# A change to a kernel

A Trainium2 kernel in raw Bass. Each change is traced through the code before it is run; then its result is given, and at the end why.

## The inputs

The reference program's inputs, by name, type and shape:

~~~text
x: float32 [128, 32, 512]
ctx_1024: float32 [128, 257, 512]
L0_xattn_Wq: float32 [512, 512]
L0_xattn_Wk: float32 [512, 512]
L0_xattn_Wv: float32 [512, 512]
L0_xattn_Wcq: float32 [512, 512]
L0_xattn_Wck: float32 [512, 512]
L0_xattn_Wcv: float32 [512, 512]
L0_xattn_gamma: float32 [512]
L0_xattn_beta: float32 [512]
L0_xattn_W1: float32 [512, 512]
L0_xattn_b1: float32 [512]
L0_attn_W_attn: float32 [512, 1536]
L0_attn_W_proj: float32 [512, 512]
L0_ffn_index_b: int32 [1024]
L0_ffn_index_t: int32 [1024]
L0_ffn_sw1: float32 [256, 512]
L0_ffn_sb1: float32 [256]
L0_ffn_sw2: float32 [256, 512]
L0_ffn_sb2: float32 [256]
L0_ffn_sw3: float32 [512, 256]
L0_ffn_sb3: float32 [512]
L0_ffn_s_ln_g: float32 [256]
L0_ffn_s_ln_b: float32 [256]
L0_ffn_sg_w: float32 [1, 512]
L0_ffn_sg_b: float32 [1]
L0_ffn_eg_w: float32 [8, 512]
L0_ffn_eg_b: float32 [8]
L0_ffn_exp_bias: float32 [8]
L0_ffn_ew1: float32 [8, 256, 512]
L0_ffn_eb1: float32 [8, 256]
L0_ffn_ew2: float32 [8, 256, 512]
L0_ffn_eb2: float32 [8, 256]
L0_ffn_ew3: float32 [8, 512, 256]
L0_ffn_eb3: float32 [8, 512]
L0_ffn_sel_ln_g: float32 [256]
L0_ffn_sel_ln_b: float32 [256]
~~~

## The kernel

This version passes the check below. Parts that the changes do not touch are left out, as marked.

~~~python
from contextlib import ExitStack
import numpy as np
import concourse.bass as bass
from concourse import mybir
F32 = mybir.dt.float32
BF16 = mybir.dt.bfloat16
F16 = mybir.dt.float16
I32 = mybir.dt.int32
ALU = mybir.AluOpType
ACT = mybir.ActivationFunctionType
AX = mybir.AxisListType
P = 128
B, T, D = 128, 32, 512
S = 257
G = P // T
TILES = B // G
C = D // P
SC = (S - 1) // P
NH = 16
HD = D // NH
HPC = P // HD
# ... lines 22 to 29 left out
HSCALE = float(HD) ** -0.5
SLOTN = 3
SLOTS = tuple(range(SLOTN))
# ... lines 33 to 36 left out
PK_WQ, PK_WV, PK_WCQ, PK_W1, PK_AFFINE, PK_WATTN, PK_W12, PK_WCV, PK_W3, PK_WPROJ, PK_Z = 0, 8, 9, 11, 12, 13, 16, 17, 18, 19, 20
NPEAK = 21
PLAIN_TOP = 1 << (D.bit_length() // 2)
SCALED_TOP = 14
EXPONENT = 0x7F800000
SELF_TOP = 18
FIRST = {
    "pe": [(3, "turn_z"), (3, "ffn_out"), (1, "set_13"), (3, "ffn_out_l"), (0, "set_01"), (2, "project_q_l"),
        (1, "turn_pc"), (0, "set_02"), (0, "set_03"), (2, "project_k_l"), (2, "project_v"), (0, "turn_xn"),
        (0, "set_04"), (0, "set_05"), (0, "set_06"), (1, "context_mix"), (2, "head_scores"), (2, "project_v_l"),
        (0, "set_07"), (0, "project_self"), (2, "set_22"), (3, "set_23"), (0, "project_self_l"), (1, "turn_w"),
        (0, "value_self"), (1, "context_out"), (0, "set_08"), (1, "context_out_l"), (2, "head_mix"),
        (0, "self_scores"), (0, "set_09"), (0, "value_self_l"), (0, "set_10"), (2, "project_out"),
        (2, "project_out_l"), (1, "turn_h2"), (0, "self_mix"), (0, "set_11"), (1, "hidden"),
        (1, "hidden_l"), (0, "turn_h"), (2, "turn_x2n"), (0, "project_query"), (0, "project_query_l"), (2, "ffn_in"),
        (1, "set_21"), (2, "ffn_in_l"), (0, "context_scores"), (1, "turn_x1n"), (1, "project_k"), (1, "project_q"),
        (0, "set_12")],
    "dve": [(3, "z_norm"), (3, "ffn_out"), (1, "set_14"), (0, "xn_moments"), (0, "set_01"), (0, "turn_xn"),
        (0, "set_02"), (0, "set_03"), (0, "set_04"), (1, "set_14b"), (1, "set_15"),
        (1, "context_mix"), (2, "head_scores"), (1, "context_total"), (1, "set_16"), (1, "context_scaled"),
        (0, "set_05"), (2, "head_total"), (2, "head_weights"), (1, "set_17"), (0, "set_06"), (0, "project_self"),
        (0, "set_07"), (1, "set_18"), (1, "context_out"), (0, "self_scores"), (0, "set_08"), (1, "context_norm"),
        (2, "project_out"), (1, "set_19"), (0, "turn_p"), (0, "self_mix"), (3, "set_23"), (0, "self_norm"), (0, "set_09"),
        (2, "x2_norm"), (1, "hidden"), (0, "set_10"), (0, "set_11"), (0, "set_12"), (0, "set_13"), (1, "out_norm"),
        (1, "x1_norm"), (1, "set_20"), (2, "ffn_in"), (2, "set_22"), (2, "silu"), (1, "set_21"),
# ... lines 62 to 70 stand in the diff
    "pool": [(2, "set_2"), (3, "turn_z"), (3, "x2_bias"), (0, "xn_moments"), (1, "set_1"), (0, "turn_xn"), (2, "head_scores"),
        (1, "turn_w"), (2, "head_mix"), (1, "context_out"), (1, "turn_h2"), (2, "project_out"), (0, "self_mix"),
        (0, "turn_h"), (1, "hidden"), (2, "turn_x2n"), (1, "out_norm"), (1, "turn_x1n"), (2, "silu")],
}
ORDER = {
    "pe": [(2, "project_q"), (3, "turn_z"), (2, "project_k_l"), (3, "ffn_out"), (3, "ffn_out_l"), (1, "turn_pc"),
        (2, "project_q_l"), (1, "context_mix"), (2, "head_scores"), (0, "turn_xn"), (2, "project_v"),
        (0, "project_self"), (0, "project_self_l"), (1, "turn_w"), (2, "project_v_l"), (1, "context_out"),
        (0, "self_scores"), (1, "context_out_l"), (0, "value_self"), (0, "value_self_l"), (2, "head_mix"), (0, "self_mix"), (2, "project_out"), (1, "turn_h2"), (2, "project_out_l"), (1, "hidden"),
        (1, "hidden_l"), (0, "turn_h"), (2, "turn_x2n"), (0, "project_query"), (0, "project_query_l"), (2, "ffn_in"),
        (0, "context_scores"), (2, "ffn_in_l"), (1, "turn_x1n"), (1, "project_k")],
    "dve": [(3, "z_norm"), (3, "ffn_out"), (0, "xn_moments"), (1, "context_total"), (0, "turn_xn"),
        (2, "head_scores"), (1, "context_mix"), (1, "context_scaled"), (2, "head_total"), (0, "project_self"),
        (2, "head_weights"), (0, "self_scores"), (1, "context_out"), (1, "context_norm"), (0, "turn_p"), (0, "self_mix"),
# ... lines 85 to 93 stand in the diff
        (1, "context_out"), (2, "head_mix"), (0, "self_mix"), (1, "turn_h2"), (2, "project_out"), (0, "turn_h"),
        (1, "hidden"), (2, "turn_x2n"), (1, "out_norm"), (1, "turn_x1n")],
}
LAST = {
    "pe": [(2, "project_q"), (3, "e_in4"), (3, "turn_z"), (2, "project_k_l"), (3, "ffn_out"), (3, "ffn_out_l"),
        (1, "turn_pc"), (2, "project_q_l"), (2, "e_zt1"), (1, "context_mix"), (2, "head_scores"), (2, "e_in3"),
        (0, "turn_xn"), (2, "project_v"), (2, "project_v_l"), (1, "turn_w"), (2, "e_out1"), (0, "project_self"),
        (1, "e_turn"), (0, "project_self_l"), (1, "e_logits"), (0, "value_self"), (1, "e_in0"), (0, "self_scores"),
        (2, "e_zt2"), (1, "context_out"), (1, "context_out_l"), (0, "value_self_l"), (2, "head_mix"),
        (1, "e_in1"), (0, "self_mix"), (2, "e_out2"), (2, "project_out"), (2, "project_out_l"), (1, "e_zt0"),
        (2, "e_zt3"), (2, "e_out3"), (1, "turn_h2"), (1, "hidden"), (0, "turn_h"), (1, "hidden_l"), (1, "e_in2"),
        (0, "project_query"), (2, "turn_x2n"), (1, "e_out0"), (0, "project_query_l"), (0, "context_scores"),
        (2, "ffn_in"), (2, "ffn_in_l"), (1, "turn_x1n"), (1, "project_k")],
    "dve": [(3, "e_zn3"), (2, "e_zn0"), (2, "context_norm"), (2, "e_bias1"), (3, "project_out"), (2, "e_z1"),
        (1, "self_norm"), (3, "x2_norm"), (2, "hidden"), (2, "out_norm"), (2, "x1_norm"), (3, "ffn_in"),
        (1, "context_scores"), (3, "silu"), (3, "z_norm"), (3, "e_total"), (2, "e_zn1"), (2, "e_bias2"),
        (3, "ffn_out"), (0, "xn_moments"), (2, "e_z2"), (0, "turn_xn"), (1, "context_mix"),
        (1, "context_total"), (1, "context_scaled"), (1, "e_moments"), (1, "e_norm"), (2, "head_scores"),
        (1, "e_gate_a"), (2, "e_zn2"), (2, "head_total"), (0, "project_self"), (1, "e_gate_b"), (2, "head_weights"),
        (1, "e_gate_c"), (1, "e_bias0"), (2, "e_bias3"), (0, "self_scores"), (2, "e_z3"), (1, "e_z0"),
        (1, "context_out"), (0, "turn_p"), (0, "self_mix")],
# ... lines 115 to 123 stand in the diff
        (2, "e_zn2"), (1, "turn_w"), (2, "head_scores"), (1, "e_zn0"), (2, "head_mix"), (2, "e_zn3"),
# ... lines 125 to 133 stand in the diff
def run_pipeline(key, work):
    done = dict.fromkeys(work, 0)
    for n in range(TILES + 5):
        table = FIRST if n < FIRST_ROUNDS else LAST if n >= TILES + LAST_FROM else ORDER
        for lag, name in LOADS if key == "sp" else table[key]:
            while name in work and done[name] <= min(n - lag, TILES - 1):
                tile = done[name]
                done[name] += 1
                work[name](tile % SLOTN, tile // SLOTN, tile)
    assert key == "sp" or all(done[name] == TILES for lag, name in LAST[key]), done
def build(nc, a):
    ctx = ExitStack()
    with ctx:
        def sem(name):
            return ctx.enter_context(nc.semaphore(name))
        def sems(name):
            return [sem(f"{name}{s}") for s in SLOTS]
        def sb(stack, name, shape, dt=F32):
            return stack.enter_context(nc.sbuf_tensor(name, shape, dt))
        def slots(stack, name, shape, dt=F32):
            return [sb(stack, f"{name}{s}", shape, dt) for s in SLOTS]
        ps_t = [ctx.enter_context(nc.psum_tensor(f"ps_t{s}", [P, 512], F32)) for s in SLOTS]
        ps_a = [ctx.enter_context(nc.psum_tensor(f"ps_a{s}", [P, 512], F32)) for s in SLOTS]
        ps_v = ctx.enter_context(nc.psum_tensor("ps_v", [P, 512], F32))
        ps_e = ctx.enter_context(nc.psum_tensor("ps_e", [P, 512], F32))
# ... lines 159 to 173 left out
        consts_ready = sem("consts_ready")
        stats_seen = sem("stats_seen")
        at = ExitStack()
        with at:
            HALF = 7 * C * D + 16
# ... lines 179 to 184 left out
            ctx_t = of_arena(3 * C * D, C * G * S).rearrange("p (c g k) -> p c g k", c=C, g=G)
            ctx_n = of_arena(3 * C * D + C * G * S, G * SC * D).rearrange("p (g c d) -> p g c d", g=G, c=SC)
            wcv, w1 = [parts_at(HALF + n * C * D, D) for n in range(2)]
            wattn = parts_at(HALF + 2 * C * D, 3 * D)
            kbd = of_arena(HALF + 5 * C * D + 16, C * G * HPC * T).rearrange("p (h c g k) -> p h c g k", c=C, g=G, h=HPC)
            pbd = of_arena(HALF + 6 * C * D + 16, NH * G * T).rearrange("p (g h q) -> p g h q", h=NH, g=G)
# ... lines 191 to 199 left out
            mask_head = sb(at, "mask_head", [P, T])
            decay = sb(at, "decay", [P, T])
# ... lines 202 to 208 left out
            iota_t = sb(at, "iota_t", [P, T])
# ... lines 210 to 227 left out
            def lined(name, at_row, shape, dt=F32):
                mine = last_slot[:, at_row * D:(at_row + 1) * D]
                if dt != F32:
                    mine = mine.bitcast(dt)[:, 0:D] if name == "act_h" else mine.bitcast(dt)[:, D:2 * D]
                if len(shape) == 3:
                    mine = mine.rearrange("p (c r) -> p c r", c=shape[1])
                return [sb(at, f"{name}{s}", shape, dt) for s in SLOTS[:-1]] + [mine]
# ... lines 235 to 237 left out
            rows3 = lined("rows3", 3, [P, D])
# ... lines 239 to 261 left out
            scored = sems("scored")
# ... lines 263 to 268 left out
            k_done, k_out, k_ready = sems("k_done"), sem("k_out"), sem("k_ready")
            heads_shifted = sems("heads_shifted")
            decayed, heads_turned = sems("decayed"), sem("heads_turned")
            pbd_ready, y_done = sem("pbd_ready"), sems("y_done")
# ... lines 273 to 289 left out
            wq_t = chunked(kbd[:].rearrange("p h c g k -> p (h c g k)"))
            wk_t = chunked(pbd[:].rearrange("p g h q -> p (g h q)"))
# ... lines 292 to 300 left out
            hot_b = rows3[1][:].bitcast(BF16)[:, 0:MC * B].rearrange("p (c b) -> p c b", c=MC)
            hot_t = p_t[1][:].bitcast(BF16)[:, 0:MC * T].rearrange("p (c t) -> p c t", c=MC)
            PRODUCT_BANKS = ((ps_a[1], ps_t[1], ps_a[2], ps_t[2]), (ps_v, ps_t[2], ps_a[2], ps_v))
            FINAL = TILES - 1
            s_last, r_last = FINAL % SLOTN, FINAL // SLOTN
            s_a, s_b = (FINAL - 2) % SLOTN, (FINAL - 1) % SLOTN
            r_a, r_b = (FINAL - 2) // SLOTN, (FINAL - 1) // SLOTN
# ... lines 308 to 319 left out
            u, gate = [rows2[s_a], rows3[s_a]], flat_rows(act_h[s_a]).bitcast(F32)
# ... lines 321 to 366 left out
            def _(sp):
# ... lines 368 to 371 left out
                def set_first(s, r, tile):
# ... lines 373 to 387 left out
                def set_rest(s, r, tile):
# ... lines 389 to 397 left out
                def load_x(s, r, tile):
                    if tile == 1:
                        return
                    sp.wait_ge(x_used[s], r + 1)
                    if tile == SLOTN - 1:
                        sp.wait_ge(low_made, LOW_Q)
                    sp.dma_start(x_in[s][:], a["x"][FINAL - tile]).then_inc(x_loaded[s], 16)
                def load_ctx_t(s, r, tile):
                    if tile:
                        sp.wait_ge(scored[(s - 1) % SLOTN], 3 * (r - (s == 0)) + 2)
                    else:
                        sp.wait_ge(product_done, 2 * C)
                    sp.dma_start(ctx_t[:], a["ctx_t"][FINAL - tile]).then_inc(ctx_t_loaded, 16)
                def load_ctx_n(s, r, tile):
                    if tile:
                        sp.wait_ge(v_done[(s - 1) % SLOTN], 3 * (r - (s == 0)) + 2)
                    else:
                        sp.wait_ge(low_made, LOW_W1)
                    sp.dma_start(ctx_n[:], a["ctx_n"][FINAL - tile]).then_inc(ctx_n_loaded, 16)
                    if tile:
                        sp.wait_ge(v_ready[(s - 1) % SLOTN], 4 * (r - (s == 0)) + 2)
                    sp.dma_start(ctx_last[:], a["ctx_last"][FINAL - tile].unsqueeze(1).to_broadcast([G, T, D])).then_inc(ctx_n_loaded, 16)
                def store_x2(s, r, tile):
                    sp.wait_ge(x2_ready[s], r + 1)
                    sp.dma_start(a["x2"][FINAL - tile], rows3[s][:]).then_inc(x2_stored[s], 16)
# ... lines 423 to 448 stand in the diff
                def load_expert_out(e):
                    sp.dma_start(of_arena(HALF * (e // EH) + EW3[e % EH], OUT).rearrange("p (c n) -> p c n", c=HC),
                                 a["ew3"][:, e]).then_inc(part_loaded[(1, 1, 2, 2, 3, 3, 3, 3)[e]], 16)
                def load_expert_bias(e, landed):
                    sp.dma_start(of_arena(HALF * (e // EH) + EB12[e % EH], 2 * H),
                                 a["eb12"][e].partition_broadcast(P)).then_inc(landed, 16)
                def e_rows(s, r, tile):
                    if tile == FINAL:
                        sp.wait_ge(x_used[s_a], r_a + 2)
                        sp.wait_ge(x2_stored[0], 32)
                        sp.dma_start(x2[:], a["x2"][FINAL]).then_inc(e_x2_loaded, 16)
                        sp.wait_ge(turned[s_a], 7 * (r_a + 1))
                        sp.wait_ge(out_stored[0], 32)
                        sp.dma_start(old[:], a["out"][FINAL]).then_inc(e_old_loaded, 16)
                def e_first(s, r, tile):
                    if tile == FINAL:
                        sp.wait_ge(q_done[s], 3 * r + 2)
                        sp.wait_ge(v_done[s], 3 * r + 1)
                        sp.dma_start(wg, a["wg"]).then_inc(small_loaded, 16)
                        for dst, name in ((bg, "bg"), (ebias, "ebias"), (falling, "falling")):
                            sp.dma_start(dst, a[name].partition_broadcast(P)).then_inc(small_loaded, 16)
                        for e in (0, 1, 2):
                            load_expert(e)
                def e_second(s, r, tile):
                    if tile == FINAL:
                        sp.wait_ge(scored[s], 3 * r + 2)
# ... lines 475 to 477 left out
                def e_third(s, r, tile):
# ... lines 479 to 487 left out
                def e_fourth(s, r, tile):
# ... lines 489 to 491 left out
                def e_fifth(s, r, tile):
                    if tile == FINAL:
                        sp.wait_ge(rows_done[s], 6 * r + 3)
                        load_expert(5)
                        sp.wait_ge(x_used[s], r + 2)
                        sp.dma_start(eb3, a["eb3"]).then_inc(bias_loaded, 16)
                def e_sixth(s, r, tile):
                    if tile == FINAL:
                        sp.wait_ge(scored[s], 3 * r + 3)
                        load_expert_out(6)
                        load_expert_out(7)
                        sp.wait_ge(v_done[s], 3 * r + 3)
                        load_expert(6)
                        load_expert(7)
                        load_expert_out(4)
                        load_expert_out(5)
                        sp.wait_ge(y_done[s], r + 1)
                        for e in range(EH, NE):
                            load_expert_bias(e, bias_loaded)
                def load_old(i):
                    sp.dma_start(old_next[:], a["out"][bass.ds(tile_of(sp, i), 1)].rearrange("a p d -> (a p) d")
                                 ).then_inc(e_old_loaded, 16)
                sp.sem_inc(e_out_stored, 16)
                for s in SLOTS:
                    sp.sem_inc(x2_stored[s], 16)
                    sp.sem_inc(out_stored[s], 16)
# ... lines 518 to 524 stand in the diff
                    sp.wait_ge(out_stored[s], 16 * (1 + len(range(s, TILES, SLOTN))))
                count = passes_to_do(sp)
                with sp.Fori(0, count) as i:
                    tile = tile_of(sp, i)
                    sp.wait_ge(x2_copied, i + 1)
                    sp.sem_inc(stats_seen, 1)
                    load_old(i + 1)
                    sp.wait_ge(e_old_loaded, 16 * i + 32)
                    sp.sem_inc(stats_seen, 1)
                    sp.wait_ge(e_out_ready, i + 1)
                    sp.sem_inc(stats_seen, 1)
                    sp.dma_start(a["out"][bass.ds(tile, 1)].rearrange("a p d -> (a p) d"), o).then_inc(e_out_stored, 16)
                    sp.wait_ge(e_out_stored, 16 * i + 32)
                    sp.sem_inc(stats_seen, 1)
                    sp.wait_ge(e_x2_loaded, 16 * i + 32)
                    sp.sem_inc(stats_seen, 1)
                sp.wait_ge(small_loaded, 16 * 4)
                sp.wait_ge(bias_loaded, 16 * (1 + EH))
                for q in range(4):
                    sp.wait_ge(part_loaded[q], PART_COUNTS[q])
            @block.gpsimd
            def _(pool):
                nc.gpsimd.memset(mhalf[:], -0.5).then_inc(consts_ready, 1)
                nc.gpsimd.memset(ones_wide[:], 1.0).then_inc(consts_ready, 1)
                nc.gpsimd.memset(ones[:], 1.0).then_inc(consts_ready, 1)
                nc.gpsimd.memset(flags[:, 1:3], 0.0)
                nc.gpsimd.memset(flags[:, 0:1], 1.0)
                nc.gpsimd.memset(flags[:, 3:4], 1.0)
                pool.wait_ge(consts_ready, 3)
                def set_1(s, r, tile):
                    if tile == 0:
                        pool.wait_ge(low_made, LOW_WCV)
                        nc.gpsimd.memset(kbd[:], 0.0).then_inc(consts_ready, 1)
                def set_2(s, r, tile):
                    if tile == 0:
                        pool.wait_ge(low_made, LOW_V)
                        nc.gpsimd.memset(pbd[:], 0.0).then_inc(consts_ready, 1)
# ... lines 562 to 566 left out
                def remainder(n, width=D):
                    def unit(s, r, tile):
                        pool.wait_ge(act_h_ready[s], 8 * r + n)
                        pool.wait_ge(act_t_ready[s], 8 * r + n)
                        chunks = slice(0, width // P)
# ... lines 572 to 574 left out
                def head_scores(s, r, tile):
# ... lines 576 to 578 left out
                    nc.gpsimd.tensor_tensor(rows3[s][:].rearrange("p (h k) -> p h k", k=T),
                                            rows1[s][:].rearrange("p (h k) -> p h k", k=T),
                                            decay[:].unsqueeze(1).to_broadcast([P, NH, T]), ALU.mult
                                            ).then_inc(decayed[s], 1)
                def x2_bias(s, r, tile):
# ... lines 584 to 587 left out
                    nc.gpsimd.tensor_tensor(rows3[s][:], rows3[s][:], b3[:], ALU.add).then_inc(x2_biased, 1)
# ... lines 589 to 594 left out
                run_pipeline("pool", {
                    "xn_moments": inverse_std(1), "self_mix": inverse_std(2), "context_out": inverse_std(3),
                    "hidden": inverse_std(4), "out_norm": inverse_std(5), "project_out": inverse_std(6),
                    "silu": inverse_std(7), "turn_xn": remainder(1), "turn_h": remainder(2), "turn_w": remainder(3),
                    "turn_h2": remainder(4), "turn_x1n": remainder(5), "head_mix": remainder(6), "turn_x2n": remainder(7),
                    "turn_z": remainder(8, H),
                    "head_scores": head_scores, "x2_bias": x2_bias, "set_1": set_1, "set_2": set_2,
# ... lines 602 to 633 left out
            def _(act):
# ... lines 635 to 701 left out
                def context_sum(s, r, tile):
# ... lines 703 to 708 left out
                def turn_w(s, r, tile):
                    act.wait_ge(turned[s], 7 * r + 3)
                    nc.scalar.copy(flat_rows(act_h[s]), ps_t[s][:]).then_inc(act_h_ready[s], 1)
                def turn_w_t(s, r, tile):
                    act.wait_ge(turned[s], 7 * r + 3)
                    nc.scalar.copy(flat_rows(act_t[s]), ps_t[s][:]).then_inc(act_t_ready[s], 1)
                def project_self(s, r, tile):
                    act.wait_ge(q_done[s], 3 * r + 1)
                    nc.scalar.activation(q_h[s], ps_a[s][:], ACT.Copy, scale=2.0 ** -SELF_TOP).then_inc(q_ready[s], 1)
                def value_self(s, r, tile):
                    act.wait_ge(v_done[s], 3 * r + 1)
                    nc.scalar.activation(v_n[s][:], ps_t[s][:], ACT.Copy, scale=unscale[:, K_WV:K_WV + 1]
                                         ).then_inc(v_ready[s], 1)
                def self_scores(s, r, tile):
                    act.wait_ge(ntop_ready[s], 2 * r + 1)
                    nc.scalar.activation(p_n[s][:, 0:P], rows3[s][:, 0:P], ACT.Exp, bias=ntop[s][:],
                                         accum_out=total[s][:, 0:1]).then_inc(p_ready[s], 1)
                def project_query(s, r, tile):
                    act.wait_ge(q_done[s], 3 * r + 2)
                    nc.scalar.activation(q_t[s][:].rearrange("p c r -> p (c r)"), ps_t[s][:], ACT.Copy,
                                         scale=unscale[:, K_WCQK:K_WCQK + 1]).then_inc(q_ready[s], 1)
                def context_scores(s, r, tile):
                    act.wait_ge(ntop_ready[s], 2 * r + 2)
                    nc.scalar.activation(p_n[s][:, 0:S], ps_a[s][:, 0:S], ACT.Exp, bias=ntop[s][:],
                                         accum_out=total[s][:, 0:1]).then_inc(p_ready[s], 1)
# ... lines 734 to 739 stand in the diff
                                         ).then_inc(k_out, 1)
                def project_q(s, r, tile):
                    act.wait_ge(q_done[s], 3 * r + 3)
                    nc.scalar.activation(q_t[s][:].rearrange("p c r -> p (c r)"), ps_t[s][:], ACT.Copy,
                                         scale=unscale[:, K_WATTN:K_WATTN + 1]).then_inc(q_ready[s], 1)
                def project_v(s, r, tile):
                    act.wait_ge(v_done[s], 3 * r + 3)
                    nc.scalar.activation(v_n[s][:], ps_v[:], ACT.Copy, scale=unscale[:, K_WATTN:K_WATTN + 1]
                                         ).then_inc(v_ready[s], 1)
                def head_scores(s, r, tile):
                    act.wait_ge(heads_shifted[s], r + 1)
                    nc.scalar.activation(rows1[s][:], rows3[s][:], ACT.Exp, scale=HSCALE).then_inc(p_ready[s], 1)
                def head_mix(s, r, tile):
                    act.wait_ge(y_done[s], r + 1)
                    nc.scalar.activation(act_h[s][:].rearrange("p c r -> p (c r)"), ps_t[s][:], ACT.Copy,
                                         scale=scale[:, K_Y:K_Y + 1]).then_inc(act_h_ready[s], 1)
                def head_mix_t(s, r, tile):
                    act.wait_ge(y_done[s], r + 1)
                    nc.scalar.activation(act_t[s][:].rearrange("p c r -> p (c r)"), ps_t[s][:], ACT.Copy,
                                         scale=scale[:, K_Y:K_Y + 1]).then_inc(act_t_ready[s], 1)
                def ffn_in(s, r, tile):
                    act.wait_ge(u_ready[s], r + 1)
                    nc.scalar.activation(v_n[s][:, 0:H], rows2[s][:, 0:H], ACT.Tanh, scale=0.5).then_inc(gate_ready[s], 1)
                def e_turn(s, r, tile):
                    if tile == FINAL:
                        act.wait_ge(act_l_ready[s_a], 8 * (r_a + 1))
                        act.wait_ge(xn_turned, 1)
                        nc.scalar.copy(flat_rows(e_xn_t), ps_t[s_a][:]).then_inc(xn_t_ready, 1)
                def e_scores(s, r, tile):
                    if tile == FINAL:
                        act.wait_ge(tanh_input, 1)
                        nc.scalar.activation(scores[:], logits[:], ACT.Tanh, scale=0.5).then_inc(tanh_ready, 1)
                def e_shares(s, r, tile):
                    if tile == FINAL:
                        act.wait_ge(tanh_input, 2)
                        nc.scalar.activation(one[:, 3:4], one[:, 2:3], ACT.Tanh, scale=0.5).then_inc(tanh_ready, 1)
                def e_gate(k):
                    def unit(s, r, tile):
                        if tile == FINAL:
                            act.wait_ge(e_u_ready, k + 1)
                            nc.scalar.activation(gate, u[k % 2][:, 0:H], ACT.Tanh, scale=0.5).then_inc(e_gate_ready, 1)
                    return unit
                def e_zt(k):
                    def unit(s, r, tile):
                        if tile == FINAL:
                            act.wait_ge(e_z_turned, k + 1)
                            nc.scalar.copy(z_t.rearrange("p c r -> p (c r)"), ps_e[:, 0:H]).then_inc(e_z_t_ready, 1)
                    return unit
                run_pipeline("act", {
                    "turn_xn": high(1, ps_t, K_PLAIN), "turn_xn_t": whole(1, ps_t, K_PLAIN),
                    "turn_h": high(2, ps_a, K_AFFINE), "turn_h_t": whole(2, ps_a, K_AFFINE),
                    "turn_h2": high(4, ps_t, K_AFFINE), "turn_h2_t": whole(4, ps_t, K_AFFINE),
# ... lines 792 to 797 stand in the diff
                    "ffn_in": ffn_in, "set_1": set_1, "set_2": set_2, "set_3": set_3, "set_4": half_product(0),
                    "set_5": half_product(1), "set_6": half_product(2), "set_7": half_product(3), "set_8": set_8,
                    "set_9": set_9, "set_wcv": half_weight(wcv_f, wcv[:, 0], K_WCV), "set_w12": half_weight(w12_f, w12[:, 0], K_W12), "set_w3": half_weight(w3_f, w3[:, 0], K_W3),
                    "set_wproj": half_weight(wproj_f, wproj[:, 0], K_WPROJ), "set_wk": half_heads(wattn_f[1], D),
                    "set_wq": half_heads(wattn_f[0], 0), "set_wv": half_heads(wattn_f[2], 2 * D),
                    "e_turn": e_turn, "e_scores": e_scores, "e_shares": e_shares,
                    **{f"e_gate{k}": e_gate(k) for k in range(EH)}, **{f"e_zt{k}": e_zt(k) for k in range(EH)}})
                for q in SLOTS:
                    act.wait_ge(x2_stored[q], 16 * (1 + len(range(q, TILES, SLOTN))))
                act.wait_ge(x_used[s_b], r_b + 2)
                act.sem_inc(x2_copied, 1)
                count = passes_to_do(act)
                with act.Fori(0, count) as i:
                    def gated(k):
                        act.wait_ge(e_u_ready, EH * (i + 1) + k + 1)
                        nc.scalar.activation(gates[k % 2], u[k % 2][:, 0:H], ACT.Tanh, scale=0.5).then_inc(e_gate_ready, 1)
                    def scaled(k):
                        act.wait_ge(z_normed, EH * i + k + 1)
                        nc.scalar.activation(zs[k % 2], zs[k % 2], ACT.Copy, scale=mine_coef[:, k:k + 1]
                                             ).then_inc(e_z_ready, 1)
                    def z_t_out(k):
                        act.wait_ge(e_z_turned, EH * (i + 1) + k + 1)
                        nc.scalar.copy(z_ts[k % 2].rearrange("p c r -> p (c r)"), z_banks[k % 2][:, 0:H]
                                       ).then_inc(e_z_t_ready, 1)
                    gated(0)
                    act.wait_ge(x2_copied, i + 1)
# ... lines 824 to 852 left out
            def _(dve):
# ... lines 854 to 883 left out
                def powers(group, rows):
                    here = slice(*GROUPS[group])
# ... lines 886 to 916 left out
                def set_03(s, r, tile):
                    if tile == 0:
                        dve.wait_ge(idx_loaded, 16 * 7)
                        step(nc.vector.tensor_copy(idx[:], idx_i[:]))
                        for k, size in ((0, B), (1, T)):
# ... lines 922 to 924 left out
                        for k, hot, values, size in ((0, hot_b, entry_of, B), (1, hot_t, iota_t, T)):
# ... lines 926 to 1044 left out
                def project_self(s, r, tile):
# ... lines 1046 to 1048 left out
                def self_scores(s, r, tile):
                    chain = Chain("self_scores", s, r)
                    dve.wait_ge(scored[s], 3 * r + 1)
# ... lines 1052 to 1054 left out
                    chain(nc.vector.scalar_tensor_tensor(rows3[s][:, 0:P], ps_a[s][:, 0:P],
                                                         unscale[:, K_SELF:K_SELF + 1], mask_self[:], ALU.mult,
                                                         ALU.add))
                    nc.vector.reduce_max(ntop[s][:], rows3[s][:, 0:P], AX.X, negate=True).then_inc(ntop_ready[s], 1)
# ... lines 1059 to 1077 left out
                def context_scores(s, r, tile):
                    dve.wait_ge(scored[s], 3 * r + 2)
# ... lines 1080 to 1098 left out
                def context_out(s, r, tile):
# ... lines 1100 to 1102 left out
                    chain(nc.vector.scalar_tensor_tensor(rows3[s][:], ps_a[s][:], row_out[s][:], rows2[s][:], ALU.mult,
                                                         ALU.add))
                    moments(chain, s, rows3[s][:], 1e-3)
                    chain.last(scaled(s, rows1[s][:], rows3[s][:], gamma[:]))
# ... lines 1107 to 1109 left out
                def hidden(s, r, tile):
# ... lines 1111 to 1114 left out
                    chain(nc.vector.scalar_tensor_tensor(rows3[s][:], ps_a[s][:], unscale[:, K_W1:K_W1 + 1], b1[:],
                                                         ALU.mult, ALU.add))
                    chain(nc.vector.scalar_tensor_tensor(rows3[s][:], rows3[s][:], 0.0, rows1[s][:], ALU.max, ALU.add))
                    moments(chain, s, rows3[s][:], 1e-3)
                    chain.last(scaled(s, rows2[s][:], rows3[s][:], gamma[:]))
# ... lines 1120 to 1130 left out
                def by_head(ap):
                    return ap.rearrange("p (h k) -> p h k", k=T)
                def per_head(ap):
                    return ap.unsqueeze(2).to_broadcast([P, NH, T])
                def head_scores(s, r, tile):
                    chain = Chain("head_scores", s, r)
                    dve.wait_ge(scored[s], 3 * r + 3)
                    sc = by_head(rows3[s][:])
                    chain(nc.vector.tensor_tensor(sc, by_head(ps_a[s][:]),
                                                  mask_head[:].unsqueeze(1).to_broadcast([P, NH, T]), ALU.add))
# ... lines 1141 to 1149 left out
                def head_weights(s, r, tile):
                    chain = Chain("head_weights", s, r)
                    sc = by_head(rows3[s][:])
# ... lines 1153 to 1155 left out
                    nc.vector.transpose(sc, by_head(rows1[s][:])).then_inc(heads_turned, 1)
                    chain.end()
                def project_out(s, r, tile):
                    chain = Chain("project_out", s, r)
                    dve.wait_ge(rows_done[s], 6 * r + 4)
                    nc.vector.scalar_tensor_tensor(rows3[s][:], ps_a[s][:], unscale[:, K_WPROJ:K_WPROJ + 1], rows2[s][:],
                                                   ALU.mult, ALU.add).then_inc(x2_ready[s], 1)
                    dve.wait_ge(x2_ready[s], r + 1)
                    moments(chain, s, rows3[s][:], 1e-5)
                    chain.end()
                def x2_norm(s, r, tile):
                    plain_norm(s, r, 6, rows1[s][:], rows3[s][:]).then_inc(rows_ready[s], 1)
# ... lines 1168 to 1187 left out
                def ffn_out(s, r, tile):
                    dve.wait_ge(rows_done[s], 6 * r + 6)
                    dve.wait_ge(x2_biased, tile + 1)
                    nc.vector.scalar_tensor_tensor(rows2[s][:], ps_a[s][:], unscale[:, K_W3:K_W3 + 1], rows3[s][:],
# ... lines 1192 to 1218 left out
                def gate_c(step, n, mine):
                    dve.wait_ge(tanh_ready, 2 * n)
                    step(nc.vector.tensor_scalar(one[:, 4:5], one[:, 3:4], 0.5, 0.5, ALU.mult, ALU.add))
                    step(nc.vector.tensor_tensor(one[:, 6:7], one[:, 4:5], mine, ALU.mult))
# ... lines 1223 to 1286 left out
                run_pipeline("dve", {
                    "xn_moments": xn_moments, "turn_xn": xn, "project_self": project_self,
                    "self_scores": self_scores, "turn_p": turn_p, "self_mix": self_mix, "self_norm": self_norm,
                    "context_scores": context_scores, "context_total": context_total, "context_mix": context_mix, "context_scaled": context_scaled,
                    "context_out": context_out, "context_norm": context_norm, "hidden": hidden, "out_norm": out_norm,
                    "x1_norm": x1_norm, "head_scores": head_scores, "head_total": head_total,
# ... lines 1293 to 1364 left out
            def _(pe):
# ... lines 1366 to 1390 left out
                def peaks_out(group):
                    def unit(s, r, tile):
                        if tile == 0:
                            lo, hi = PEAKS[group]
                            pe.wait_ge(consts_ready, 3)
# ... lines 1396 to 1406 left out
                def set_05(s, r, tile):
                    if tile == 0:
                        pe.wait_ge(list_step, HOT)
                        pe.wait_ge(scale_step, GROUP_STEPS)
                        for g in range(G):
                            for c in range(MC):
                                mm = nc.tensor.matmul(ps_e[T * g:T * (g + 1), 0:TILES], hot_t[:, c, :],
                                                      hot_b[:, c, g::G], start=(c == 0), stop=(c == MC - 1),
# ... lines 1415 to 1504 left out
                def self_scores(s, r, tile):
                    pe.wait_ge(q_ready[s], 4 * r + 2)
                    pe.wait_ge(act_l_ready[s], 8 * r + 1)
                    for c in range(C):
                        here = slice(c * P, (c + 1) * P)
# ... lines 1510 to 1513 left out
                    mm.then_inc(scored[s], 1)
# ... lines 1515 to 1519 left out
                def context_scores(s, r, tile):
                    pe.wait_ge(q_ready[s], 4 * r + 3)
                    pe.wait_ge(ctx_t_loaded, 16 * tile + 16)
                    for c in range(C):
                        for g in range(G):
                            mm = nc.tensor.matmul(ps_a[s][T * g:T * (g + 1), 0:S], q_t[s][:, c, T * g:T * (g + 1)],
                                                  ctx_t[:, c, g, :], start=(c == 0), stop=(c == C - 1),
                                                  skip_group_check=True)
                    mm.then_inc(scored[s], 1)
                def turn_pc(s, r, tile):
# ... lines 1530 to 1533 left out
                def context_mix(s, r, tile):
                    pe.wait_ge(p_t_ready[s], 2 * r + 2)
                    pe.wait_ge(ctx_n_loaded, 32 * tile + 32)
                    for c in range(SC):
                        for g in range(G):
                            mm = nc.tensor.matmul(ps_a[s][T * g:T * (g + 1), :],
                                                  p_t[s][:, c * P + T * g:c * P + T * (g + 1)], ctx_n[:, g, c, :],
                                                  start=(c == 0), stop=(c == SC - 1), skip_group_check=True)
                    mm.then_inc(v_done[s], 1)
                def project_v(s, r, tile):
                    if tile:
                        pe.wait_ge(v_ready[(s - 1) % SLOTN], 4 * (r - (s == 0)) + 4)
                    high(value_bank, 5, wattn, 2 * D)(s, r, tile)
                def head_scores(s, r, tile):
                    pe.wait_ge(q_ready[s], 4 * r + 4)
                    pe.wait_ge(k_ready, 64 * (tile + 1))
                    for c in range(C):
                        for g in range(G):
                            mm = nc.tensor.matmul(ps_a[s][T * g:T * (g + 1), c * P:(c + 1) * P],
                                                  q_t[s][:, c, T * g:T * (g + 1)],
                                                  kbd[:, :, c, g, :],
                                                  start=True, stop=True, skip_group_check=True)
                    mm.then_inc(scored[s], 1)
                def head_mix(s, r, tile):
                    pe.wait_ge(pbd_ready, 64 * (tile + 1))
                    pe.wait_ge(v_ready[s], 4 * r + 4)
                    for c in range(C):
                        for h in range(HPC):
                            head = c * HPC + h
                            mm = nc.tensor.matmul(ps_t[s][HD * h:HD * (h + 1), c * P:(c + 1) * P],
                                                  v_n[s][:, HD * head:HD * (head + 1)],
                                                  pbd[:, :, head, :],
                                                  start=True, stop=True, skip_group_check=True)
                    mm.then_inc(y_done[s], 1)
# ... lines 1568 to 1579 left out
                def e_turn(s, r, tile):
# ... lines 1581 to 1635 left out
                run_pipeline("pe", {
                    "turn_xn": turn(ps_t, rows1, rows_ready, 6, 1), "project_self": after(LOW_WQK, high_t(ps_a, 1, wqk)),
                    "project_self_l": low_t(ps_a, 1, wqk, q_done), "value_self": after(LOW_WV, high(ps_t, 1, wv, whole=1)),
# ... lines 1639 to 1641 left out
                    "context_scores": context_scores, "turn_pc": turn_pc, "context_mix": context_mix,
                    "turn_w": turn(ps_t, v_n, v_ready, 4, 3),
# ... lines 1644 to 1646 left out
                    "project_k": after(LOW_K, high_t(ps_a, 5, wattn, D)), "project_k_l": low_t(ps_a, 5, wattn, k_done, D),
                    "project_q": after(LOW_Q, high_t(ps_t, 5, wattn, 0, whole=5)), "project_q_l": low_t(ps_t, 5, wattn, q_done, 0),
                    "project_v": after(LOW_V, project_v), "project_v_l": low(value_bank, 5, wattn, v_done, 2 * D),
                    "head_scores": head_scores, "head_mix": head_mix, "project_out": after(LOW_WPROJ, high(ps_a, 6, wproj)),
# ... lines 1651 to 1658 left out
                    "set_23": set_23, "e_turn": e_turn, "e_logits": e_logits,
# ... lines 1660 to 1713 left out
def layout(v):
    names = {k.replace("L0_", "", 1): np.asarray(x) for k, x in v.items()}
    cx = names["ctx_1024"].reshape(TILES, G, S, D)[::-1].reshape(B, S, D)
    w = {k[6:]: names[k] for k in names if k.startswith("xattn_")}
    f = {k[4:]: names[k] for k in names if k.startswith("ffn_")}
    at = {
        "x": names["x"].reshape(TILES, P, D)[::-1],
        "ctx_t": cx.reshape(TILES, G, S, C, P).transpose(0, 4, 3, 1, 2),
        "ctx_n": cx[:, :SC * P].reshape(TILES, G, SC, P, D).transpose(0, 3, 1, 2, 4),
        "ctx_last": cx[:, S - 1].reshape(TILES, G, D),
        "wq_t": rows_on_partitions(w["Wq"].T), "wk_t": rows_on_partitions(w["Wk"].T),
        "wcq_t": rows_on_partitions(w["Wcq"].T), "wck_t": rows_on_partitions(w["Wck"].T),
# ... lines 1726 to 1729 left out
        "w12": rows_on_partitions(np.concatenate([f["sw1"], f["sw2"]]).T), "w3": rows_on_partitions(f["sw3"].T),
        "b12": np.concatenate([f["sb1"], f["sb2"]]), "b3": f["sb3"], "ln_g": f["s_ln_g"], "ln_b": f["s_ln_b"],
        "wg": rows_on_partitions(np.concatenate([f["sg_w"], f["eg_w"]]).T),
# ... lines 1733 to 1740 left out
    at["entry_of"] = np.arange(B, dtype=np.float32).reshape(TILES, G)[::-1].reshape(B)
# ... lines 1742 to 1744 left out
    at["iota_t"] = np.arange(T, dtype=np.float32)
    at["mask_self"] = np.where((r[:, None] // T == r[None, :] // T) & (r[None, :] <= r[:, None]), 0.0, NEG)
    at["mask_head"] = np.where(r[None, :T] <= r[:, None] % T, 0.0, NEG)
    at["mask_entry"] = r[:, None] // T == np.arange(G)[None, :]
# ... lines 1749 to 1752 left out
    at["decay"] = weight[np.clip(r[:, None] % T - r[None, :T], 0, T - 1)]
# ... lines 1754 to 1756 left out
def kernel(**inputs):
# ... lines 1758 to 1767 left out
    return np.ascontiguousarray(r.results[0]["out_0"][::-1]).reshape(B, T, D)
~~~

## The check

Each version is built for the chip and then run in the instruction-level simulator with its race detector on. The run must end, and the outputs must be finite and agree with the reference within bounds. A version can fail by a data race, a semaphore race, a deadlock, NaN or inf, wrong values, a read of memory that it has not written, or a refusal by the build. The simulator fills memory that was never written with NaN and refuses most reads of bytes that still belong to an earlier tile.

## Change 1, to the kernel above

~~~diff
--- before.py
+++ after.py
@@ -62,9 +62,9 @@
         (0, "context_scores")],
     "act": [(2, "turn_x1n"), (1, "set_w12"), (0, "set_1"), (3, "ffn_in"), (0, "set_2"), (2, "turn_x1n_t"),
         (3, "turn_z"), (3, "turn_z_t"), (1, "context_scores"), (0, "set_3"), (2, "project_q"), (1, "set_w3"),
-        (1, "turn_pc"), (2, "project_k"), (0, "turn_xn_t"), (0, "turn_xn"), (1, "set_wproj"), (1, "context_sum"),
+        (1, "turn_pc"), (2, "project_k"), (2, "heads_k"), (0, "turn_xn_t"), (0, "turn_xn"), (1, "set_wproj"), (1, "context_sum"),
         (2, "head_scores"), (1, "context_scaled"), (0, "project_self"), (2, "project_v"), (0, "set_4"),
-        (1, "turn_w"), (0, "set_5"), (1, "turn_w_t"), (1, "set_wk"), (1, "set_wq"), (2, "head_mix_t"),
+        (1, "turn_w"), (0, "set_5"), (1, "turn_w_t"), (1, "set_wk"), (1, "set_wq"), (2, "heads_p"), (2, "head_mix_t"),
         (2, "head_mix"), (0, "self_scores"), (0, "value_self"), (0, "set_6"), (0, "set_7"),
         (1, "turn_h2_t"), (0, "set_8"), (1, "turn_h2"), (0, "turn_h"), (0, "turn_h_t"), (2, "turn_x2n_t"),
         (0, "set_9"), (2, "turn_x2n"), (1, "set_wv"), (0, "project_query"), (0, "set_wcv")],
@@ -85,9 +85,9 @@
         (2, "project_out"), (0, "self_norm"), (2, "x2_norm"), (1, "hidden"), (1, "out_norm"), (1, "x1_norm"),
         (2, "ffn_in"), (0, "context_scores"), (2, "silu")],
     "act": [(3, "turn_x2n_t"), (2, "turn_x1n"), (3, "ffn_in"), (2, "turn_x1n_t"), (3, "turn_z"), (3, "turn_z_t"),
-        (1, "context_scores"), (2, "project_k"), (1, "turn_pc"), (2, "project_q"), (0, "turn_xn_t"), (0, "turn_xn"),
+        (1, "context_scores"), (2, "project_k"), (1, "turn_pc"), (2, "heads_k"), (2, "project_q"), (0, "turn_xn_t"), (0, "turn_xn"),
         (1, "context_sum"), (2, "head_scores"), (1, "context_scaled"), (0, "project_self"), (1, "turn_w"),
-        (1, "turn_w_t"), (0, "self_scores"), (2, "project_v"), (0, "value_self"), (2, "head_mix"),
+        (1, "turn_w_t"), (0, "self_scores"), (2, "heads_p"), (2, "project_v"), (0, "value_self"), (2, "head_mix"),
         (2, "head_mix_t"), (1, "turn_h2"), (1, "turn_h2_t"), (0, "turn_h"), (0, "turn_h_t"), (2, "turn_x2n"),
         (0, "project_query")],
     "pool": [(3, "silu"), (3, "turn_z"), (3, "x2_bias"), (0, "xn_moments"), (0, "turn_xn"), (2, "head_scores"), (1, "turn_w"),
@@ -115,9 +115,9 @@
     "act": [(3, "head_mix_t"), (3, "head_mix"), (2, "turn_h2"), (2, "turn_h2_t"), (2, "e_zt0"), (2, "e_gate1"),
         (1, "turn_h"), (3, "e_zt3"), (1, "turn_h_t"), (1, "project_query"), (3, "turn_x2n"), (3, "turn_x2n_t"),
         (2, "turn_x1n"), (3, "ffn_in"), (2, "turn_x1n_t"), (1, "context_scores"), (3, "turn_z"), (3, "turn_z_t"),
-        (1, "turn_pc"), (2, "project_k"), (2, "project_q"), (1, "context_sum"), (0, "turn_xn_t"),
+        (1, "turn_pc"), (2, "project_k"), (2, "project_q"), (2, "heads_k"), (1, "context_sum"), (0, "turn_xn_t"),
         (1, "context_scaled"), (0, "turn_xn"), (2, "e_zt1"), (1, "turn_w_t"), (2, "e_gate2"), (1, "turn_w"),
-        (1, "e_turn"), (2, "head_scores"), (0, "project_self"), (2, "project_v"), (0, "self_scores"),
+        (1, "e_turn"), (2, "head_scores"), (0, "project_self"), (2, "project_v"), (0, "self_scores"), (2, "heads_p"),
         (0, "value_self"), (1, "e_scores"), (1, "e_shares"), (1, "e_gate0"), (2, "e_zt2"),
         (2, "e_gate3")],
     "pool": [(2, "turn_x1n"), (3, "silu"), (3, "turn_z"), (3, "x2_bias"), (0, "xn_moments"), (0, "turn_xn"), (1, "e_norm"),
@@ -125,9 +125,9 @@
         (1, "context_out"), (0, "self_mix"), (2, "project_out"), (1, "turn_h2"), (0, "turn_h"), (1, "e_zn1"),
         (1, "hidden"), (2, "turn_x2n"), (1, "out_norm")],
 }
-LOADS = [(0, "load_x"), (0, "set_first"), (0, "set_rest"), (0, "load_ctx_t"), (2, "heads_k"),
+LOADS = [(0, "load_x"), (0, "set_first"), (0, "set_rest"), (0, "load_ctx_t"),
          (3, "store_x2"), (1, "e_first"), (1, "e_second"), (1, "e_rows"), (2, "e_fifth"), (3, "store"),
-         (0, "load_ctx_n"), (2, "heads_p"), (1, "e_third"), (1, "e_fourth"), (2, "e_sixth")]
+         (0, "load_ctx_n"), (1, "e_third"), (1, "e_fourth"), (2, "e_sixth")]
 STEPS = {"xn_moments": 2, "self_scores": 1, "turn_p": 1, "self_mix": 4, "context_scaled": 2, "context_out": 4, "hidden": 5,
          "out_norm": 3, "head_scores": 2, "head_total": 1, "head_weights": 1, "project_out": 2, "ffn_in": 1, "silu": 4}
 FIRST_ROUNDS, LAST_FROM = 4, -2
@@ -423,26 +423,6 @@
                 def store(s, r, tile):
                     sp.wait_ge(out_ready[s], r + 1)
                     sp.dma_start(a["out"][FINAL - tile], rows2[s][:]).then_inc(out_stored[s], 16)
-                def heads_k(s, r, tile):
-                    sp.wait_ge(k_out, tile + 1)
-                    if tile == 0:
-                        sp.wait_ge(consts_ready, 4)
-                    else:
-                        sp.wait_ge(scored[(s - 1) % SLOTN], 3 * (r - (s == 0)) + 3)
-                    for h in range(HPC):
-                        mine = slice(HD * h, HD * (h + 1))
-                        sp.dma_start(kbd[mine, h, :, :, :].rearrange("p c g k -> p (c g k)"), rows3[s][mine, :]
-                                     ).then_inc(k_ready, 16)
-                def heads_p(s, r, tile):
-                    sp.wait_ge(heads_turned, tile + 1)
-                    if tile == 0:
-                        sp.wait_ge(consts_ready, 5)
-                    else:
-                        sp.wait_ge(y_done[(s - 1) % SLOTN], r + (s > 0))
-                    for g in range(G):
-                        mine = slice(T * g, T * (g + 1))
-                        sp.dma_start(pbd[mine, g, :, :].rearrange("p h q -> p (h q)"), rows3[s][mine, :]
-                                     ).then_inc(pbd_ready, 16)
                 def load_expert(e):
                     sp.dma_start(of_arena(HALF * (e // EH) + EW12[e % EH], WIDE).rearrange("p (c n) -> p c n", c=C),
                                  a["ew12"][:, e]).then_inc(part_loaded[(0, 0, 0, 1, 3, 3, 3, 3)[e]], 16)
@@ -518,7 +498,7 @@
                 load_weights()
                 run_pipeline("sp",
                              {"load_x": load_x, "load_ctx_t": load_ctx_t, "load_ctx_n": load_ctx_n, "store": store,
-                              "store_x2": store_x2, "heads_k": heads_k, "heads_p": heads_p, "set_first": set_first, "set_rest": set_rest,
+                              "store_x2": store_x2, "set_first": set_first, "set_rest": set_rest,
                               "e_rows": e_rows, "e_first": e_first, "e_second": e_second, "e_third": e_third,
                               "e_fourth": e_fourth, "e_fifth": e_fifth, "e_sixth": e_sixth})
                 for s in SLOTS:
@@ -734,6 +714,26 @@
                 def turn_pc(s, r, tile):
                     act.wait_ge(p_turned[s], r + 1)
                     nc.scalar.copy(p_t[s][:], ps_t[s][:, 0:SC * P]).then_inc(p_t_ready[s], 1)
+                def heads_k(s, r, tile):
+                    act.wait_ge(k_out, tile + 1)
+                    if tile == 0:
+                        act.wait_ge(consts_ready, 4)
+                    else:
+                        act.wait_ge(scored[(s - 1) % SLOTN], 3 * (r - (s == 0)) + 3)
+                    for h in range(HPC):
+                        mine = slice(HD * h, HD * (h + 1))
+                        nc.scalar.dma_start(kbd[mine, h, :, :, :].rearrange("p c g k -> p (c g k)"), rows3[s][mine, :]
+                                     ).then_inc(k_ready, 16)
+                def heads_p(s, r, tile):
+                    act.wait_ge(heads_turned, tile + 1)
+                    if tile == 0:
+                        act.wait_ge(consts_ready, 5)
+                    else:
+                        act.wait_ge(y_done[(s - 1) % SLOTN], r + (s > 0))
+                    for g in range(G):
+                        mine = slice(T * g, T * (g + 1))
+                        nc.scalar.dma_start(pbd[mine, g, :, :].rearrange("p h q -> p (h q)"), rows3[s][mine, :]
+                                     ).then_inc(pbd_ready, 16)
                 def project_k(s, r, tile):
                     act.wait_ge(k_done[s], r + 1)
                     nc.scalar.activation(rows3[s][:], ps_a[s][:], ACT.Copy, scale=unscale[:, K_WATTN:K_WATTN + 1]
@@ -792,6 +792,7 @@
                     "turn_x1n": high(5, ps_t, K_PLAIN), "turn_x1n_t": whole(5, ps_t, K_PLAIN),
                     "turn_x2n": high(6, ps_t, K_PLAIN), "turn_x2n_t": whole(6, ps_t, K_PLAIN),
                     "turn_z": high(7, ps_t, K_Z, H), "turn_z_t": whole(7, ps_t, K_Z, H), "value_self": value_self,
+                    "heads_k": heads_k, "heads_p": heads_p,
                     "project_self": project_self, "self_scores": self_scores, "project_query": project_query,
                     "context_scores": context_scores, "turn_pc": turn_pc, "turn_w": turn_w, "turn_w_t": turn_w_t, "context_sum": context_sum, "context_scaled": context_scaled, "project_k": project_k,
                     "project_q": project_q, "project_v": project_v, "head_scores": head_scores, "head_mix": head_mix, "head_mix_t": head_mix_t,
~~~

### Trace

1. The diff, in order.
- FIRST "act": `(2, "heads_k")` goes in after `project_k`, and `(2, "heads_p")` before `head_mix_t`.
- ORDER "act": `heads_k` goes in after `turn_pc`, and `heads_p` after `self_scores`.
- LAST "act": `heads_k` goes in after `project_q`. `heads_p` goes in after `(0, "self_scores")`, ahead of `(0, "value_self")`, `(1, "e_scores")` and `(1, "e_shares")`.
- LOADS loses both names.
- Both functions leave the `sp` block and its `run_pipeline` dictionary.
- Both enter the `act` block and dictionary with `act.wait_ge` and `nc.scalar.dma_start`. Buffers: `rows3`, `kbd`, `pbd`. Semaphores: `k_out`, `scored`, `heads_turned`, `y_done`, `consts_ready`, `k_ready`, `pbd_ready`.

2. Counts and legality. D=512 and NH=16 give HD=32 and HPC=4; T=32 gives G=4. Each unit issues four DMAs of 16, so tile 0 reaches 64, tile 16 reaches 1088 and tile 31 reaches 2048. PE waits `64 * (tile + 1)`, the full sum each time. Both operands are SBUF, and slices such as `kbd[mine, h, :, :, :]` keep the partition in dim 0. The Trainium skill (DMA: Bandwidth & Descriptors) lists plain copies issued from ACT as HWDGE, like those from SP. The DMAs are legal.

3. Can `heads_k` read `rows3` before the activation has landed, now that both are on ACT? `project_k` ends `.then_inc(k_out, 1)` and the unit begins `act.wait_ge(k_out, tile + 1)`. The increment sits on the activation itself, so it marks completion. Tile 0 waits 1 and tile 31 waits 32. `project_k` stands earlier in all three tables at the same lag 2, so no self-wait arises.

4. Can `heads_k` overwrite `kbd` early? Tile 0 waits `consts_ready` 4, which follows `set_1`'s memset. For tile 1 (s=1, r=0) the wait is `scored[0]` >= 3, the third score of tile 0. For tile 3 (s=0, r=1) it is `scored[2]` >= 3. For tile 31 (s=1, r=10) it is `scored[0]` >= 33, tile 30's head scores. PE issues those one round earlier, with inputs ACT has already produced. This closes without a cycle.

5. Does `heads_p` keep its data order? `heads_turned` is incremented by DVE's transpose into `rows3`, and the unit waits tile+1. For tile 1 it waits `y_done[0]` >= 1, for tile 3 `y_done[2]` >= 1, and for tile 31 (s=1, r=10) `y_done[0]` >= 11. These are the same values as before. The memory order holds; what has changed is that a wait on a DVE result now blocks everything behind it on ACT.

6. What must DVE finish before `head_weights`, and does any of it need ACT work now behind `heads_p`? First the direct chain: ACT `head_scores` increments `p_ready`, Pool increments `decayed`, and DVE transposes. ACT's `head_scores` precedes `heads_p` in FIRST, ORDER and LAST, so the direct chain is satisfied.

7. FIRST and ORDER, other DVE units ahead of `head_weights`. In ORDER they include `context_scaled`, `head_total` and `project_self`. ACT's `context_sum`, `context_scaled` and `project_self` are all ahead of `heads_p`. In FIRST the neighbours are `context_scaled`, `set_05` and `head_total`; at tile 0 `heads_p` also needs `consts_ready` 5, from Pool's `set_2` after LOW_V, and `set_wv` was already issued on ACT at lag 1. The printed lines show no cycle here, although several set bodies are left out.

8. LAST, round by round. TILES=32 and LAST applies for n >= 30. Lag 2 means that tile 28 goes in round 30, tile 29 in round 31, tile 30 in round 32 and tile 31 in round 33. The expert units act only under `if tile == FINAL`, where FINAL=31. At lag 1 that is round 32. In rounds 30 and 31 the ACT expert gate units return at once, so those rounds meet nothing new.

9. Round 32 on ACT, in the printed order: ... `e_turn`(31), `head_scores`(30), `project_v`(30), `heads_p`(30), then `e_scores`(31), `e_shares`(31). `heads_p`(30) begins `act.wait_ge(heads_turned, 31)`. `e_scores` is the first to produce `tanh_ready`, with `nc.scalar.activation(scores[:], logits[:], ACT.Tanh, scale=0.5).then_inc(tanh_ready, 1)`.

10. Round 32 on DVE, in the printed order: `head_scores`(30), `e_gate_a`(31), `e_zn2`, `head_total`(30), `e_gate_b`(31), `head_weights`(30), `e_gate_c`(31). The 31st `heads_turned` increment comes from `head_weights`(30), behind `e_gate_b`(31). Does `e_gate_b` need `tanh_ready`? Its body lies in left-out lines. The printed parts frame it: `e_scores` waits `tanh_input` 1, `e_shares` waits `tanh_input` 2 and reads `one[:, 2:3]`, and `gate_c` waits `tanh_ready` `2 * n` and reads `one[:, 3:4]`. Two tanh hand-offs separate three gate parts: a offers the logits, b takes the scores and offers `one[:, 2:3]`, and c takes the share. On that reading b waits for the first `tanh_ready`.

11. The cycle then is: `heads_p`(30) on ACT waits for `head_weights`(30); that sits behind `e_gate_b`(31) on DVE; that waits for `e_scores`(31); that sits behind `heads_p`(30) on ACT. The Trainium skill (PSUM) states that the ScalarE and VectorE queues are strict FIFO, and the waits here stand in each engine's own instruction stream, so neither engine can pass its wait. In the old version `heads_p` waited on `sp`, leaving ACT free to run `e_scores`.

12. Does anything else release it? `heads_turned` is incremented only by the transpose shown. The `tanh_ready` increments printed before the closing loop are those of `e_scores` and `e_shares`, both behind the wait. Nothing printed breaks the cycle.

13. Remaining place: SP loses the two units' waits, on `k_out`, `scored`, `heads_turned`, `y_done` and `consts_ready`. Its later loads carry their own, for example `load_ctx_t` waits `scored[...]` at `+ 2` and `e_sixth` waits `scored`, `v_done` and `y_done`. In `store_x2`, `x2_ready` follows the whole head chain. No overwrite is shown.

14. Weighing: data order and counts hold, and the fixed order in LAST closes a loop between ACT and DVE in round 32, on every schedule, given that `e_gate_b` consumes `scores`. That left-out wait is the only uncertainty. The forecast is a hang.

Verdict before the run: it deadlocks (chance of passing: 9 in 100).

### Result

The version deadlocked.

~~~text
DeadlockException: Deadlock detected!
simulate(): machine quiescent with 15 timeline(s) still parked — deadlock:
  Core 0: DVE waits for ACT, ACT waits for DVE.
  The program has branches, so an instruction said to be still to come may never run.
  Core 0: DVE is stuck at I-8698 (TensorScalarPtr, kernel.py:1209): tanh_ready (Sem240) is 0 and must be >= 1. ACT I-4371 (Activation, kernel.py:771) would add 1, b
~~~

## Trying a fix

Steps 9 to 11 found this fault. DVE's stuck I-8698 needs `tanh_ready` >= 1 and has 0; ACT I-4371 is the Tanh of `e_scores`, behind `heads_p`; the message is cut after "add 1, b". `heads_p` must follow both Tanh units in LAST.

~~~diff
--- before.py
+++ after.py
@@ -118,6 +118,6 @@
         (1, "turn_pc"), (2, "project_k"), (2, "project_q"), (2, "heads_k"), (1, "context_sum"), (0, "turn_xn_t"),
         (1, "context_scaled"), (0, "turn_xn"), (2, "e_zt1"), (1, "turn_w_t"), (2, "e_gate2"), (1, "turn_w"),
-        (1, "e_turn"), (2, "head_scores"), (0, "project_self"), (2, "project_v"), (0, "self_scores"), (2, "heads_p"),
-        (0, "value_self"), (1, "e_scores"), (1, "e_shares"), (1, "e_gate0"), (2, "e_zt2"),
+        (1, "e_turn"), (2, "head_scores"), (0, "project_self"), (2, "project_v"), (0, "self_scores"),
+        (0, "value_self"), (1, "e_scores"), (1, "e_shares"), (2, "heads_p"), (1, "e_gate0"), (2, "e_zt2"),
         (2, "e_gate3")],
     "pool": [(2, "turn_x1n"), (3, "silu"), (3, "turn_z"), (3, "x2_bias"), (0, "xn_moments"), (0, "turn_xn"), (1, "e_norm"),
~~~

In round 32 ACT now issues both Tanh units before it waits for `heads_turned` 31, so DVE can pass `e_gate_b` and reach `head_weights`. `e_gate0` stays behind, since `e_bias0` follows `head_weights` on DVE. Counts and buffers do not change. The remaining risk is a second cycle in round 33, where `e_zt2` and `e_gate3` stand behind `heads_p`(31); DVE places `e_bias3` after `head_weights`, so a pass is likely. Chance of passing: 86 in 100.

The patched version passed the check.

The run confirms that the moved `heads_p` ends the deadlock and that round 33 brings no second one; the patched version was not run on a chip. "must follow both Tanh units" is too strong: only the first Tanh stands in the cycle, so a place between `e_scores` and `e_shares` would likely do. The patch delays `heads_p` behind both. That `e_gate_b` holds the wait is inferred, since its body is left out.

## Why change 1 failed

The deciding rule is each engine's program order, from the code: a wait in an engine's stream holds back all that stands behind it there. The Trainium skill (PSUM) gives ScalarE and VectorE strict FIFO queues, so a chip would hang too (not run). Before the change the same wait stood on `sp`, where it held back no activation.

The trace in hindsight. The trace reached the real cause. Steps 9 to 11 decided it, and they hold.

Recounted: 32 tiles, 64 per tile on `k_ready` and `pbd_ready`, 33 for `scored[0]` and 11 for `y_done[0]` at tile 31, round 32 for lag 1 at tile 31.

Step 10 inferred the wait of `e_gate_b` from left-out lines; the message settles that DVE needs `tanh_ready` 1 while it is 0, though it does not name the unit. Step 7 also rested partly on left-out set bodies; the patched version leaves the FIRST and ORDER placements as they were and passes. The trace named no second fault, and the run showed none.

To carry over. When an instruction and its wait move from one engine's stream to another's, trace, in every order table, what its awaited producer needs and whether any of that comes later on the new engine, the closing rounds with their extra units included.
